# A change to a kernel

A Trainium2 kernel in raw Bass. Each change is traced through the code before it is run; then its result is given, and at the end why.

## The inputs

From the reference program:

~~~python
kernel_name = 'mk_early_fusion_d1_tok_img256_r4_0d6dc0'
~~~

The reference program's inputs, by name, type and shape:

~~~text
x: float32 [2, 64, 128, 64]
txt: float32 [2, 128, 64]
L0_tok_W: float32 [64, 1152]
L0_attn_W_qkv: float32 [64, 192]
L0_attn_b_qkv: float32 [192]
L0_attn_W_out: float32 [64, 64]
L0_attn_b_out: float32 [64]
L0_ffn_ln1_w: float32 [64]
L0_ffn_ln2_w: float32 [64]
L0_ffn_wq: float32 [64, 64]
L0_ffn_wk: float32 [32, 64]
L0_ffn_wv: float32 [32, 64]
L0_ffn_wo: float32 [64, 64]
L0_ffn_router_w: float32 [8, 64]
L0_ffn_w1: float32 [8, 170, 64]
L0_ffn_w2: float32 [8, 64, 170]
L0_ffn_w3: float32 [8, 170, 64]
~~~

## The kernel

This version passes the check below. Parts that the changes do not touch are left out, as marked.

~~~python
from contextlib import ExitStack
import concourse.bass as bass
from concourse import mybir
F32 = mybir.dt.float32
F32R = mybir.dt.float32r
BF16 = mybir.dt.bfloat16
U32 = mybir.dt.uint32
ALU = mybir.AluOpType
ACT = mybir.ActivationFunctionType
AX = mybir.AxisListType
P = 128
B, C, T, V = 2, 64, 128, 64
PATCH, STRIDE = 16, 8
NBLK = T // STRIDE + 1
NPATCH = T // STRIDE
NF = 2 * (PATCH // 2 + 1)
RUN = 4
TOK = V * NPATCH
TXT = 128
L = TOK + TXT
TILES = L // P
GT = 3
GROUPS = TILES // GT
NG = B * GROUPS
NT = B * TILES
GW = GT * P
NH, NKV, HD = 4, 2, 16
NE, HID = 8, 170
NCH = NE * HID
PAIRS = NE // 2
CUT = (0, 114, 226, 340)
CHUNKS = PAIRS * 3
HIDP = 114
WCOLS = 2 * NCH + NE
LN_SCALE = 2.0 ** 40
LN2_20 = 20 * 0.6931471805599453
# ... lines 37 to 42 stand in the diff
FOLDS = -(-C // FOLD)
SPLITS = 4
def chunk(c):
    return (c // 3) * 2 * HID + CUT[c % 3], CUT[c % 3 + 1] - CUT[c % 3]
# ... lines 47 to 54 stand in the diff
        items += [(stages[s - skew * i], n) for i, n in enumerate(groups) if 0 <= s - skew * i < len(stages)]
    return items
def merged(main, side):
    if not side:
        return list(main)
    order = [((i + 0.5) / len(main), 0, item) for i, item in enumerate(main)]
    order += [((i + 0.5) / len(side), 1, item) for i, item in enumerate(side)]
    return [item for _, _, item in sorted(order, key=lambda x: x[:2])]
def maxima_items(tiles):
    items, waiting = [], []
    for t in tiles:
        units = len(s1_units(t))
        for i in range(units):
            items.append(("max", t, i))
            if waiting and i in (1, 2):
                items.append((("row_turn", "row_put")[i - 1], waiting[0]))
        waiting = [t]
    return items + [("row_turn", waiting[0]), ("row_put", waiting[0])]
def attention_items(groups):
    items, tail = [], []
    for n in groups:
        steps = GT * (n % GROUPS) + GT
        for j in range(steps):
            items += [("score", n, j, h) for h in range(NH)]
            items[-2:-2] = [("weigh", n, j - 1)] if j else tail
            if j == 1 and tail:
# ... lines 81 to 86 stand in the diff
        order += [(first + (last - first) * (i + 0.5) / len(items), k + 1, item) for i, item in enumerate(items)]
    return [item for _, _, item in sorted(order, key=lambda x: x[:2])]
STAGES_TOKENS = [f"tap{i}" for i in range(2 * RUN)] + ["tok_copy", "tok_turn", "tok_place"]
STAGES_A = ["a_stats", "a_rstd", "a_norm", "a_turn", "a_xT", "a_qkv", "a_square", "a_r", "a_s4", "a_rq", "a_q2", "a_kv", "a_end"]
STAGES_KV = ["kv_sum", "kv_rsqrt", "kv_scale", "kv_turn", "kv_T", "kv_out", "kv_end"]
STAGES_B = ["b_mix", "b_h1", "b_rr", "b_norm", "b_turn", "b_hT", "b_proj", "b_copy", "b_rope", "b_split"] + [
    f"b_{what}{r}" for r in range(GT) for what in ("qk", "put")]
STAGES_ROW = ["row_turn", "row_put"]
STAGES_W = ["w_turn", "w_yT", "w_out", "w_x2", "w_rs", "w_norm", "w_ft", "w_fT", "w_route", "w_top", "w_exp", "w_weights"]
# ... lines 96 to 103 stand in the diff
    chains = (STAGES_ROW, STAGES_TOKENS, STAGES_A, STAGES_KV, STAGES_B, STAGES_W)
    chain_of = {k: chain for chain in chains for k in chain}
    done, holder, out = set(), {}, []
    def emit(item):
        if item in done:
            return
        kind, n = item[:2]
        chain = chain_of.get(kind, (kind,))
        i = chain.index(kind)
        if i:
            emit((chain[i - 1], n))
        if kind in FREED_BY and n >= 2:
# ... lines 116 to 125 stand in the diff
        done.add(item)
        out.append(item)
    for item in items:
        emit(item)
    return out
def plan():
    g = [list(range(GROUPS * b, GROUPS * b + GROUPS)) for b in range(B)]
    tiles = [list(range(GT * n, GT * n + GT)) for n in range(NG)]
    def batch(b, side_a=(), side_b=()):
        return merged(wave(g[b], STAGES_A, SKEW), side_a) + merged([(k, b) for k in STAGES_KV] + wave(g[b], STAGES_B, SKEW), side_b)
    order = [(k, 0) for k in STAGES_TOKENS] + batch(0, [(k, 1) for k in STAGES_TOKENS], [("split", i) for i in range(SPLITS + 1)])
    order += maxima_items(tiles[0])
    main = attention_items(g[0])
# ... lines 139 to 148 stand in the diff
            return ctx.enter_context(nc.sbuf_tensor(name, shape, dt))
        def sem(name):
            return ctx.enter_context(nc.semaphore(name))
        X = sb("X", [P, B, NBLK, RUN, V])
        early = sb("early", [P, 2 * NG * GW])
        xnT = early[0:C + 1, 0:NG * GW].rearrange("p (n q) -> p n q", n=NG)
        q2T = early[0:C, NG * GW:2 * NG * GW].rearrange("p (n q) -> p n q", n=NG)
# ... lines 156 to 158 left out
        cut = lambda first, k, pat, **kw: work[:, first * GT * C:(first + 2 * k) * GT * C].rearrange(pat, s=2, c=C, **kw)
# ... lines 160 to 165 left out
        WH = sb("WH", [P, WCOLS], F32R)
        WL = sb("WL", [P, WCOLS], F32R)
        W2 = sb("W2", [HIDP, CHUNKS, P])
# ... lines 169 to 177 left out
        bias = sb("bias", [P, 5])
        b_eps5, b_eps6, b_zero, b_20, b_eps11 = (bias[:, i:i + 1] for i in range(5))
# ... lines 180 to 193 left out
        H = sb("H", [P, NT, C])
# ... lines 195 to 199 left out
        yT = feat[0:C, :, :]
# ... lines 201 to 203 left out
        QT = sb("QT", [P, NH, NT * P], F32R)
        KT = sb("KT", [P, NKV, NT * P], F32R)
        VA = sb("VA", [P, NT, NKV, 32])
        MXC = sb("MXC", [P, NT, NH, 3])
        NM = sb("NM", [P, NT, NH])
        ML = sb("ML", [P, NT, NH, 2], F32R)
        Xf = X[:, :, :, :, :].rearrange("p b k r v -> p (b k r v)")
        WR = Xf[:, 0:WCOLS + 1]
        PR = Xf[:, 0:PRING * NH * GW].rearrange("p (s h q) -> p s h q", s=PRING, h=NH)
        yo = PRING * NH * GW
        YS = Xf[:, yo:yo + 2 * GW].rearrange("p (s q) -> p s q", s=2)
        YN = Xf[:, yo + 2 * GW:yo + 2 * GW + NT * C].rearrange("p (t h e) -> p t h e", h=NH, e=HD)
        FL = sb("FL", [P, 2, GT, 2, C], F32R)
        FT = sb("FT", [P, NG, GW], F32R)
        RL = sb("RL", [P, NT, NE])
        TOP = sb("TOP", [P, NT, NE])
        IDX = sb("IDX", [P, NT, NE], U32)
# ... lines 221 to 229 stand in the diff
            tok_done h_fm h_tp h_copied a_var a_rstd a_xn a_tp a_xT a_qk a_v a_sqr a_vc a_r a_q4 a_kk a_n2 a_rq a_q2n
            a_kv a_kvs a_q2tp a_q2T p_c p_rc p_kvs p_tp p_kvT p_kvo p_kvoS
            b_o b_h1 b_var b_rstd b_rr b_hn b_h2 b_tp b_hT b_q b_qkc b_rt b_hl b_qt b_qT b_kT
            s_done s_max s_nm s_ml s_mt s_mT st_done e_done m_done pv_done y_cp y_tp y_n
            w_tp w_yT w_o w_h w_ss w_rs w_fl w_ft w_fT w_r w_lg w_e w_wt
            m_a m_b m_s m_h m_y m_yw m_tr
            ve_chain ac_chain po_chain""".split()
        z = {n: sem(n) for n in names}
        block = ctx.enter_context(nc.Block())
        order = plan()
        def follow(stages):
            for kind, *args in order:
                if kind in stages:
                    stages[kind](*args)
        def linker(eng, chain):
            count = [0]
            def link(ins):
                count[0] += 1
                ins.then_inc(chain, 1)
                eng.wait_ge(chain, count[0])
            return link
        def bc(ap, shape):
            return ap.unsqueeze(len(ap.shape)).to_broadcast(shape)
        def tiles(n):
            return slice(GT * n, GT * n + GT)
        @block.sync
        def _(sp):
            full = FOLD * NF * (FOLDS - 1)
            sp.dma_start(dft_sb[:, :], dft).then_inc(z["s_wtok"], 16)
            sp.dma_start(Wt[:, 0:FOLDS - 1, :], w_tok[0:full, :].rearrange("(g p) c -> p g c", p=FOLD * NF)).then_inc(z["s_wtok"], 16)
            sp.dma_start(Wt[0:C * NF - full, FOLDS - 1, :], w_tok[full:C * NF, :]).then_inc(z["s_wtok"], 16)
            for b in range(B):
                loaded = (z["s_x0"], z["s_x1"])[b]
                xb = x[b].rearrange("c (k h r) v -> h c k r v", h=2, r=RUN)
                for h in range(2):
                    rows = slice(64 * h, 64 * h + 64)
                    sp.dma_start(X[rows, b, 0:NBLK - 1, :, :], xb[h]).then_inc(loaded, 16)
                    sp.dma_start(X[rows, b, NBLK - 1, :, :], x[b][:, T - 1:T, :].to_broadcast([C, RUN, V])).then_inc(loaded, 16)
            sp.wait_ge(z["tok_done"], 1)
            for h in range(2):
                sp.dma_start(WR[64 * h:64 * h + 64, :], w_exp).then_inc(z["s_wf"], 16)
# ... lines 271 to 277 stand in the diff
        def _(po):
            link = linker(po, z["po_chain"])
            po.memset(bias[:, 0:1], 1e-5)
            po.memset(bias[:, 1:2], 1e-6)
            po.memset(bias[:, 2:3], 0.0)
            po.memset(bias[:, 4:5], 1e-11)
            po.memset(bias[:, 3:4], LN2_20).then_inc(z["c_bias"], 1)
            link(po.memset(identb[:, :], 0.0))
            link(po.memset(maskb[:, :], 0.0))
            po.affine_select(out=identb[:, :], in_=identb[:, :], compare_op=ALU.not_equal, fill=1.0, base=0,
                             pattern=[[-1, P]], channel_multiplier=1).then_inc(z["c_bf"], 1)
            po.affine_select(out=maskb[:, :], in_=maskb[:, :], compare_op=ALU.is_ge, fill=NEG, base=0,
# ... lines 290 to 294 left out
            po.memset(QT[64:P, NH // 2:, :].bitcast(F32), 0.0).then_inc(z["w_rows"], 1)
            link(po.memset(KT[64:P, :, :].bitcast(F32), 0.0))
            po.memset(KT[64:66, :, :].bitcast(F32), 1.0).then_inc(z["w_ones"], 1)
            po.wait_ge(z["w_ones"], 1)
            def split(i):
# ... lines 300 to 302 left out
                if i < SPLITS:
                    po.tensor_scalar(part(WR, i), part(WR, i), WR[:, WCOLS:WCOLS + 1], None, ALU.mult).then_inc(z["w_mul"], 1)
                if i:
                    po.wait_ge(z["w_hi"], i)
                    po.tensor_tensor(part(WL, i - 1), part(WR, i - 1), part(WH, i - 1), ALU.subtract).then_inc(z["w_split"], 1)
            def a_q4(n):
# ... lines 309 to 312 left out
                po.tensor_tensor(Q4[:, n % 2, :, :], q, q, ALU.mult).then_inc(z["a_q4"], 1)
            def a_k(n):
                r = st[:, n, 21:27].rearrange("p (t two) -> p t two", two=2)
                k = QK2[:, n % 2, :, 1, :]
                po.wait_ge(z["a_r"], n + 1)
                if n >= 2:
                    po.wait_ge(z["a_kv"], n - 1)
                link(po.tensor_tensor(KK[:, n % 2, :, 0, :], k, bc(r[:, :, 1], [P, GT, C]), ALU.mult))
                po.tensor_tensor(KK[:, n % 2, :, 1, :], KK[:, n % 2, :, 0, :], KK[:, n % 2, :, 0, :], ALU.mult).then_inc(z["a_kk"], 1)
            def b_rope(n):
# ... lines 323 to 333 left out
                po.tensor_tensor(RT[:, s, 0], RT[:, s, 0], RT[:, s, 1], ALU.add).then_inc(z["b_rt"], 1)
            def max_split(t, i):
# ... lines 336 to 338 left out
                link(po.tensor_copy(ML[:, t, :, 0], NM[:, t, :]))
                po.tensor_tensor(ML[:, t, :, 1], NM[:, t, :], ML[:, t, :, 0], ALU.subtract).then_inc(z["s_ml"], 1)
            steps = [0]
            def causal(n, j, h):
                if h < NH - 1:
                    return
                steps[0] += 1
                if j >= GT * (n % GROUPS):
                    q0 = P * (j - GT * (n % GROUPS))
                    po.wait_ge(z["e_done"], NH * steps[0])
                    dia = PR[:, (steps[0] - 1) % PRING, :, q0:q0 + P]
                    po.affine_select(out=dia, in_=dia, compare_op=ALU.is_ge, fill=0.0, base=0,
                                     pattern=[[0, NH], [1, P]], channel_multiplier=-1).then_inc(z["m_done"], 1)
# ... lines 352 to 368 stand in the diff
            ac.dma_start(small[:, :], w_small).then_inc(z["s_wa"], 16)
            ac.dma_start(cst[:, :], consts).then_inc(z["s_cst"], 16)
            ac.dma_start(H[:, TILES - 1:NT:TILES, :], txt.rearrange("b p c -> p b c")).then_inc(z["s_txt"], 16)
            ac.wait_ge(z["c_bias"], 1)
            ac.preload_act_table_set("natural_log_exp_and_others")
            def rsqrt(dst, src, tmp, scale, eps):
                link(ac.activation(tmp, src, ACT.Ln, bias=eps, scale=scale))
                return ac.activation(dst, tmp, ACT.Exp, bias=b_zero, scale=-0.5)
            def rsqrt_tiny(dst, src, tmp, rows=P):
                link(ac.activation(tmp, src, ACT.Ln, bias=b_zero[0:rows], scale=LN_SCALE))
                return ac.activation(dst, tmp, ACT.Exp, bias=b_20[0:rows], scale=-0.5)
            def split(i):
                if i < SPLITS:
                    part = lambda w: w[:, WCOLS // SPLITS * i:WCOLS // SPLITS * (i + 1)]
                    ac.wait_ge(z["w_mul"], i + 1)
                    ac.activation(part(WH), part(WR), ACT.Copy).then_inc(z["w_hi"], 1)
            def tok_copy(b):
                ac.wait_ge(z["tok_done"], b + 1)
                for half in range(2):
                    rows = slice(C * half, C * half + C)
                    ac.activation(hfm[rows, :].rearrange("p (v k) -> p v k", k=NPATCH),
                                  bank[2][rows, :].rearrange("p (k v) -> p v k", k=NPATCH), ACT.Copy).then_inc(z["h_fm"], 1)
            def tok_place(b):
                ac.wait_ge(z["h_tp"], b + 1)
                ac.activation(H[:, TILES * b:TILES * b + 8, :].rearrange("p (h t) c -> p h t c", h=2),
                              bank[7][:, :].rearrange("p (t h c) -> p h t c", t=4, h=2), ACT.Copy).then_inc(z["h_copied"], 1)
            def a_stats(n):
                ac.wait_ge(z["a_var"], n + 1)
                rsqrt(st[:, n, 12:15], MV[:, n, :, 1], st[:, n, 9:12], 1.0, b_eps5).then_inc(z["a_rstd"], 1)
            def a_norm(n):
                ac.wait_ge(z["a_tp"], n + 1)
                ac.activation(xnT[0:C, n, :], bank[6][0:C, 0:GW], ACT.Copy).then_inc(z["a_xT"], 1)
            def a_qkv(n):
                if n == 0:
                    ac.wait_ge(z["c_ones"], 1)
                if n >= 2:
                    ac.wait_ge(z["a_q2n"], n - 1)
                    ac.wait_ge(z["a_kv"], n - 1)
# ... lines 407 to 409 left out
                ac.activation(V1[:, n % 2, :, 0:C], bank[6][:, 0:GT * C].rearrange("p (t c) -> p t c", c=C), ACT.Copy).then_inc(z["a_vc"], 1)
            def a_sums(n):
                ac.wait_ge(z["a_n2"], n + 1)
                rsqrt_tiny(st[:, n, 33:36], st[:, n, 27:30], st[:, n, 30:33]).then_inc(z["a_rq"], 1)
            def a_kv(n):
                ac.wait_ge(z["a_q2tp"], n + 1)
                ac.activation(q2T[:, n, :], bank[6][0:C, 0:GW], ACT.Copy).then_inc(z["a_q2T"], 1)
# ... lines 417 to 423 left out
            def b_turn(n):
                ac.wait_ge(z["b_tp"], n + 1)
                ac.activation(hnT[:, n % 2, :], bank[6][0:C, 0:GW], ACT.Copy).then_inc(z["b_hT"], 1)
            def b_qkv(n):
# ... lines 428 to 431 left out
                ac.activation(QKs[:, n % 2, :, :, :].rearrange("p t h e -> p t (h e)"), q[:, :, 0:96], ACT.Copy).then_inc(z["b_qkc"], 1)
                ac.activation(VA[:, tiles(n), :, 0:HD], q[:, :, 96:128].rearrange("p t (v e) -> p t v e", e=HD), ACT.Copy).then_inc(z["b_qkc"], 1)
            def b_put(t):
                ac.wait_ge(z["b_qt"], t + 1)
                ac.activation(QT[0:64, :, t * P:t * P + P], bank[6][0:64, :].rearrange("p (h q) -> p h q", h=NH), ACT.Copy).then_inc(z["b_qT"], 1)
            units = [0]
            def score(n, j, h):
                q0 = max(0, P * (j - GT * (n % GROUPS)))
                u = units[0]
                units[0] += 1
                step = u // NH
                if step >= PRING and h == 0:
                    ac.wait_ge(z["pv_done"], step - PRING + 1)
# ... lines 445 to 451 stand in the diff
                if n >= 2:
                    ac.wait_ge(z["y_tp"], n - 1)
# ... lines 454 to 482 stand in the diff
            ve.memset(QT[64:P, 0:NH // 2, :].bitcast(F32), 0.0).then_inc(z["w_rows"], 1)
            ve.memset(xnT[C:C + 1, :, :], 1.0)
            ve.wait_ge(z["s_cst"], 16)
            ve.tensor_copy(identr[:, :], ident)
# ... lines 487 to 499 left out
            ve.tensor_scalar(Wffn[:, :], Wffn[:, :], ln1_sb[:, 0:1], None, ALU.mult).then_inc(z["w_small"], 1)
            ve.wait_ge(z["wvo_ready"], 1)
            ve.tensor_tensor(WVO[:, :], bank[6][0:C + 1, P:P + C], bout[:, :], ALU.add).then_inc(z["wvo_done"], 1)
            def stats(n, done):
# ... lines 504 to 508 left out
                ins.then_inc(done, 1)
            def normalised(n, dst, rstd, done):
                for r in range(GT):
                    ins = ve.tensor_scalar(dst(r), H[:, GT * n + r, :], MV[:, n, r, 0:1], st[:, n, rstd + r:rstd + r + 1], ALU.subtract, ALU.mult)
                ins.then_inc(done, 1)
            def a_stats(n):
                ve.wait_ge(z["h_copied"], n // GROUPS + 1)
# ... lines 516 to 518 left out
            def a_norm(n):
                ve.wait_ge(z["a_rstd"], n + 1)
                normalised(n, lambda r: D[:, GT * n + r, :], 12, z["a_xn"])
            def a_r(n):
# ... lines 523 to 526 left out
                ve.reciprocal(r, r).then_inc(z["a_r"], 1)
            def a_s4(n):
                r = st[:, n, 21:27]
                ve.wait_ge(z["a_r"], n + 1)
                rq = r.rearrange("p (t two) -> p t two", two=2)[:, :, 0]
                ve.wait_ge(z["a_q4"], n + 1)
# ... lines 533 to 536 left out
            def a_q2(n):
                rq = st[:, n, 21:27].rearrange("p (t two) -> p t two", two=2)[:, :, 0]
                ve.wait_ge(z["a_rq"], n + 1)
# ... lines 540 to 545 left out
            def a_end(n):
                b, g = divmod(n, GROUPS)
                ve.wait_ge(z["a_kv"], n + 1)
# ... lines 549 to 554 left out
            def kv_sum(b):
                ve.wait_ge(z["a_kvs"], GROUPS * (b + 1))
                ve.tensor_scalar(kst[:, b, 0:1], KVA[C:P, b, C:C + 1], 1e-24, None, ALU.max).then_inc(z["p_c"], 1)
            def kv_scale(b):
                ve.wait_ge(z["p_rc"], b + 1)
                ve.tensor_scalar(KVS[:, b, :], KVA[0:C, b, 0:C], kst[:, b, 2:3], L ** -0.5, ALU.mult, ALU.mult).then_inc(z["p_kvs"], 1)
# ... lines 561 to 566 left out
            def b_out(n):
                ve.wait_ge(z["b_o"], n + 1)
                ve.tensor_tensor(H[:, tiles(n), :], H[:, tiles(n), :], bank[7][:, 0:GT * C].rearrange("p (t c) -> p t c", c=C), ALU.add).then_inc(z["b_h1"], 1)
# ... lines 570 to 578 left out
            def b_split(n):
# ... lines 580 to 583 left out
                link(ve.tensor_copy(HL[:, s, :, :, 0, :], RT[:, s, 0]))
                link(ve.tensor_tensor(HL[:, s, :, :, 1, :], RT[:, s, 0], HL[:, s, :, :, 0, :], ALU.subtract))
                for slot in range(2):
                    ve.tensor_copy(HL[:, s, :, 0:NH, 2 + slot, :], HL[:, s, :, 0:NH, 1 - slot, :])
                ve.tensor_copy(HL[:, s, :, NH:6, 2:4, :].rearrange("p t h a e -> p t h (a e)"),
                               HL[:, s, :, NH:6, 0:2, :].rearrange("p t h a e -> p t h (a e)")).then_inc(z["b_hl"], 1)
            def b_put(t):
                ve.wait_ge(z["b_qt"], t + 1)
                ve.tensor_copy(KT[0:64, :, t * P:t * P + P], bank[7][0:64, 0:NKV * P].rearrange("p (h q) -> p h q", h=NKV)).then_inc(z["b_kT"], 1)
            unit = [0]
            def row_max(t, i):
                h, k, w, _ = s1_units(t)[i]
# ... lines 596 to 608 stand in the diff
                rs = st[:, n, 40:52].rearrange("p (t h) -> p t h", t=GT)
                link(ve.reciprocal(rs, y[:, :, :, HD]))
                ve.tensor_tensor(YN[:, tiles(n), :, :], y[:, :, :, 0:HD], bc(rs, [P, GT, NH, HD]), ALU.mult).then_inc(z["y_n"], 1)
            def w_out(n):
                ve.wait_ge(z["w_o"], n + 1)
                link(ve.tensor_tensor(D[:, tiles(n), :], D[:, tiles(n), :], bank[7][:, 0:GT * C].rearrange("p (t c) -> p t c", c=C), ALU.add))
                for r in range(GT):
                    x2 = D[:, GT * n + r, :]
                    ins = ve.tensor_tensor_reduce(SQ[:, n % 2, r, :], x2, x2, 1.0, 0.0, ALU.mult, ALU.add, st[:, n, 27 + r:28 + r])
                ins.then_inc(z["w_ss"], 1)
            def w_norm(n):
                ve.wait_ge(z["w_rs"], n + 1)
# ... lines 621 to 625 left out
                if n >= 2:
                    ve.wait_ge(z["w_ft"], n - 1)
                link(ve.tensor_copy(FL[:, n % 2, :, 0, :], D[:, tiles(n), :]))
                ve.tensor_tensor(FL[:, n % 2, :, 1, :], D[:, tiles(n), :], FL[:, n % 2, :, 0, :], ALU.subtract).then_inc(z["w_fl"], 1)
            def w_route(n):
# ... lines 631 to 634 left out
                ve.tensor_tensor(RL[:, t3, :], lg, bc(st[:, n, 52:55], [P, GT, NE]), ALU.add).then_inc(z["w_lg"], 1)
            def w_weights(n):
# ... lines 637 to 641 left out
                link(ins)
                for t in range(GT * n, GT * n + GT):
                    ins = ve.max_index(IDX[:, t, :], TOP[:, t, :], RL[:, t, :])
                link(ins)
                ve.tensor_copy(IDF[:, t3, :], IDX[:, t3, 0:2])
                link(ve.tensor_tensor(st[:, n, 58:61], TOP[:, t3, 0], TOP[:, t3, 1], ALU.add))
                link(ve.scalar_tensor_tensor(out=st[:, n, 58:61], in0=st[:, n, 55:58], scalar=1e-9, in1=st[:, n, 58:61],
                                             op0=ALU.mult, op1=ALU.add))
                link(ve.reciprocal(st[:, n, 58:61], st[:, n, 58:61]))
                for t in range(GT * n, GT * n + GT):
                    ve.tensor_scalar(WA[:, t, :], iota, IDF[:, t, 0:1], TOP[:, t, 0:1], ALU.is_equal, ALU.mult)
                    ins = ve.tensor_scalar(WB[:, t, :], iota, IDF[:, t, 1:2], TOP[:, t, 1:2], ALU.is_equal, ALU.mult)
# ... lines 654 to 684 stand in the diff
            for i in range(FOLDS):
                k = min(FOLD, C - FOLD * i)
                for h in range(2):
                    ins = pe.matmul(bank[2 + i // 4][64 * h:64 * h + 64, (i % 4) * FOLD * PATCH:((i % 4) * FOLD + k) * PATCH], Wt[0:k * NF, i, :],
                                    dft_sb[0:k * NF, 0:k * PATCH], start=True, stop=True, tile_position=(0, 64 * h))
# ... lines 690 to 695 left out
            reader = {}
            def take(i, read, count):
                if i in reader:
                    pe.wait_ge(*reader[i])
                reader[i] = (z[read], count)
                return bank[i]
# ... lines 702 to 712 left out
            def tok_turn(b):
                pe.wait_ge(z["h_fm"], 2 * b + 2)
                dst = take(7, "h_copied", b + 1)
# ... lines 716 to 718 left out
            def turn(dst, src, done):
                for r in range(GT):
                    ins = pe.transpose(dst[0:C, P * r:P * r + P], src(r), ident)
                ins.then_inc(z[done], 1)
            def turn_split(dst, src):
                return pe.matmul(dst, src, identr[:, :], start=True, stop=True)
            def a_norm(n):
                pe.wait_ge(z["a_xn"], n + 1)
                turn(take(6, "a_xT", n + 1), lambda r: D[:, GT * n + r, :], "a_tp")
            def a_qkv(n):
                if n == 0:
                    pe.wait_ge(z["w_small"], 1)
                pe.wait_ge(z["a_xT"], n + 1)
                dst = take(7, "a_sqr", n + 1)
# ... lines 733 to 735 left out
                dst = take(6, "a_vc", n + 1)
# ... lines 737 to 739 left out
            def a_kv(n):
                pe.wait_ge(z["a_kk"], n + 1)
                pe.wait_ge(z["a_vc"], n + 1)
                dst = take(7, "a_kvs", n + 1)
# ... lines 744 to 746 left out
                ins.then_inc(z["a_kv"], 1)
                pe.wait_ge(z["a_q2n"], n + 1)
                turn(take(6, "a_q2T", n + 1), lambda r: Q2[:, n % 2, r, :], "a_q2tp")
            def kv_turn(b):
                pe.wait_ge(z["p_kvs"], b + 1)
                pe.transpose(take(6, "p_kvT", b + 1)[0:C, 0:C], KVS[:, b, :], ident[0:C, 0:C]).then_inc(z["p_tp"], 1)
            def kv_out(b):
                pe.wait_ge(z["p_kvT"], b + 1)
                pe.matmul(take(7, "p_kvoS", b + 1)[0:C, 0:C], KVST[:, b, :], Wout[:, :], start=True, stop=True).then_inc(z["p_kvo"], 1)
            def b_out(n):
                pe.wait_ge(z["p_kvoS"], n // GROUPS + 1)
                pe.wait_ge(z["a_q2T"], n + 1)
                dst = take(7, "b_h1", n + 1)
# ... lines 760 to 767 left out
            def b_qkv(n):
                pe.wait_ge(z["b_hT"], n + 1)
                dst = take(7, "b_qkc", 2 * n + 2)
# ... lines 771 to 773 left out
            def b_qk(t):
                pe.wait_ge(z["b_hl"], t // GT + 1)
                src = HL[:, t // GT % 2, t % GT].rearrange("p h a e -> p h (a e)")
                dst = take(6, "b_qT", t + 1)
                for h in range(NH):
                    turn_split(dst[0:64, P * h:P * h + P], src[:, h])
                dst = take(7, "b_kT", t + 1)
                for h in range(NKV):
                    ins = turn_split(dst[0:64, P * h:P * h + P], src[:, NH + h])
                ins.then_inc(z["b_qt"], 1)
            unit = [0]
            def row_max(t, i):
                b = t // TILES
                h, k, w, diag = s1_units(t)[i]
                u = unit[0]
                unit[0] += 1
                if u == 0:
                    pe.wait_ge(z["c_bf"], 2)
                    pe.wait_ge(z["w_ones"], 1)
                    pe.wait_ge(z["w_rows"], 2)
# ... lines 794 to 802 stand in the diff
                    ins = pe.matmul(o[:, w - P:w], identb[:, :], maskb[:, :], start=False, stop=True)
# ... lines 804 to 810 stand in the diff
            units = [0]
            steps = [0]
            diagonals = [0]
            def score(n, j, h):
                g = n % GROUPS
                q0 = max(0, P * (j - GT * g))
                key = (n // GROUPS) * L + P * j
                u = units[0]
# ... lines 819 to 835 stand in the diff
                    pe.wait_ge(z["m_done"], diagonals[0])
                for h in range(NH):
                    ins = pe.matmul(bank[5][32 * h:32 * h + 32, q0:GW], VA[:, (n // GROUPS) * TILES + j, h // 2, :],
                                    PR[:, i % PRING, h, q0:GW], start=(j == 0), stop=(j == GT * g + GT - 1), tile_position=(0, 32 * h))
                ins.then_inc(z["pv_done"], 1)
            def y_turn(n):
                pe.wait_ge(z["y_cp"], n + 1)
                dst = take(7, "y_n", n + 1)
                for r in range(GT):
                    ins = pe.transpose(dst[:, P * r:P * r + P], YS[:, n % 2, P * r:P * r + P], ident)
# ... lines 846 to 852 stand in the diff
                for r in range(GT):
                    ins = pe.matmul(dst[:, C * r:C * r + C], yT[:, n % 2, P * r:P * r + P], WoT[:, :], start=True, stop=True)
# ... lines 855 to 861 stand in the diff
            def w_route(n):
                if n == 0:
                    pe.wait_ge(z["w_split"], SPLITS)
                pe.wait_ge(z["w_fT"], n + 1)
                dst = take(7, "w_lg", n + 1)
                for r in range(GT):
                    for w, first in ((WH, True), (WL, False)):
                        ins = pe.matmul(dst[:, NE * r:NE * r + NE], FT[:, n, P * r:P * r + P], w[:, 2 * NCH:WCOLS], start=first, stop=not first)
# ... lines 870 to 911 stand in the diff
    import concourse.bacc as bacc
    from concourse.bass_utils import run_bass_kernel_spmd
    c = np.ascontiguousarray
    f = np.arange(PATCH // 2 + 1)[:, None] * np.arange(PATCH)[None, :] * (2 * np.pi / PATCH)
# ... lines 916 to 918 left out
    table = lambda a, b: np.concatenate([a, b], axis=1).reshape(TILES, P, HD).transpose(1, 0, 2).reshape(P, TILES * HD)
    consts = np.concatenate([np.eye(P), table(np.cos(angle), np.cos(angle)), table(-np.sin(angle), np.sin(angle)),
                             np.tile(np.arange(NE), (P, 1))], axis=1)
# ... lines 922 to 935 left out
    for i in range(CHUNKS):
        first, end = CUT[i % 3], CUT[i % 3 + 1]
# ... lines 938 to 948 left out
~~~

## The check

Each version is built for the chip and then run in the instruction-level simulator with its race detector on. The run must end, and the outputs must be finite and agree with the reference within bounds. A version can fail by a data race, a semaphore race, a deadlock, NaN or inf, wrong values, a read of memory that it has not written, or a refusal by the build. The simulator fills memory that was never written with NaN and refuses most reads of bytes that still belong to an earlier tile.

## Change 1, to the kernel above

~~~diff
--- before.py
+++ after.py
@@ -37,6 +37,7 @@
 NEG = -1e30
 PRING = 4
 HRING = 4
+YRING = 3
 MLAG = 2
 SKEW = 3
 FOLD = P // NF
@@ -47,8 +48,20 @@
 def s1_units(tile):
     n = (tile % TILES + 1) * P
     return [(h, k, min(512, n - k), k + 512 >= n) for k in range(0, n, 512) for h in range(NH)]
+MAX_WIDE = sum(len(s1_units(t)) for t in range(TILES + GT))
+SCORE_WIDE = NH * (sum(range(GT, TILES + 1, GT)) + GT)
 def s1_chunks(tile):
     return -(-(tile % TILES + 1) * P // 512)
+def max_bank(u):
+    return u % 2 if u < MAX_WIDE else 0
+def score_bank(u):
+    return 2 + (u % 3 if u < SCORE_WIDE else u % 2)
+def spare_bank(n):
+    return 6 if n < GROUPS else 5
+def expert_banks(u):
+    return (1, 4) if u < GROUPS * CHUNKS else (u % 2, 2 + u % 2)
+def pair_bank(v):
+    return 6 if v < GROUPS * PAIRS else 4 + v % 4
 def wave(groups, stages, skew):
     items = []
     for s in range(len(stages) + skew * (len(groups) - 1)):
@@ -81,6 +94,19 @@
                 items.append(("y_turn", n - 1))
         tail = [("weigh", n, steps - 1), ("y_copy", n)]
     return items + tail + [("y_turn", groups[-1])]
+def expert_items(group, last):
+    items = []
+    first, end = CHUNKS * group, CHUNKS * (last + 1)
+    for u in range(first, end + MLAG + 1):
+        if first <= u - 1 < end:
+            items.append(("gate", u - 1))
+        if u < end:
+            items.append(("hidden", u))
+        if u > first + MLAG and (u - MLAG) % 3 == 0:
+            items.append(("weight", (u - MLAG) // 3 - 1))
+        if first <= u - MLAG < end:
+            items.append(("combine", u - MLAG))
+    return items
 def spread(main, *sides):
     order = [((i + 0.5), 0, item) for i, item in enumerate(main)]
     for k, (first, last, items) in enumerate(sides):
@@ -96,8 +122,8 @@
 TAKES = {"tok_turn": {7: "tok_place"}, "a_turn": {6: "a_xT"}, "a_qkv": {6: "a_square", 7: "a_square"}, "a_kv": {6: "a_end", 7: "a_end"},
          "kv_turn": {6: "kv_T"}, "kv_out": {7: "kv_end"}, "b_mix": {7: "b_h1"}, "b_turn": {6: "b_hT"}, "b_proj": {7: "b_copy"},
          "b_qk0": {6: "b_put0", 7: "b_put0"}, "b_qk1": {6: "b_put1", 7: "b_put1"}, "b_qk2": {6: "b_put2", 7: "b_put2"},
-         "w_turn": {6: "w_yT"}, "w_out": {7: "w_x2"}, "w_ft": {6: "w_fT"}, "w_route": {7: "w_top"},
-         "row_turn": {6: "row_put"}, "y_turn": {7: None}}
+         "w_turn": {None: "w_yT"}, "w_out": {7: "w_x2"}, "w_ft": {None: "w_fT"}, "w_route": {7: "w_top"},
+         "row_turn": {7: "row_put"}, "y_turn": {7: None}}
 FREED_BY = {"a_square": "a_kv", "b_norm": "b_turn", "b_turn": "b_proj", "b_copy": "b_rope", "b_rope": "b_split", "b_split": "b_qk2",
             "w_turn": "w_out", "w_norm": "w_ft"}
 def settled(items):
@@ -116,10 +142,11 @@
             emit((FREED_BY[kind], n - 2))
         if kind == "b_qk0" and n:
             emit(("b_put2", n - 1))
-        for bank in TAKES.get(kind, {}):
+        taken = {spare_bank(n) if bank is None else bank: reader for bank, reader in TAKES.get(kind, {}).items()}
+        for bank in taken:
             if bank in holder:
                 emit(holder[bank])
-        for bank, reader in TAKES.get(kind, {}).items():
+        for bank, reader in taken.items():
             holder.pop(bank, None)
             if reader:
                 holder[bank] = (reader, n)
@@ -139,10 +166,11 @@
     at = [main.index(("score", n, 0, 0)) for n in range(GROUPS)]
     order += spread(main, (at[0], at[1] - 5, maxima_items(tiles[1])), (at[1] - 5, at[2] - 5, maxima_items(tiles[2])),
                     (0, len(main), batch(1)))
-    order += maxima_items(tiles[3])
-    order += spread(attention_items(g[1]), (at[0], at[1] - 5, maxima_items(tiles[4])), (at[1] - 5, at[2] - 5, maxima_items(tiles[5])),
-                    (at[2], len(main), wave(g[0], STAGES_W, SKEW)))
-    return settled(order + wave(g[1], STAGES_W, SKEW))
+    order += spread(maxima_items(tiles[3]), (0, len(maxima_items(tiles[3])), wave(g[0], STAGES_W, SKEW)))
+    main = attention_items(g[1]) + wave(g[1], STAGES_W, SKEW)
+    order += spread(main, (at[0], at[1] - 5, maxima_items(tiles[4])), (at[1] - 5, at[2] - 5, maxima_items(tiles[5])),
+                    (at[1], len(main), expert_items(0, GROUPS - 1)))
+    return settled(order + expert_items(GROUPS, NG - 1))
 def build(nc, x, txt, w_tok, w_small, w_exp, w_2, dft, consts, out):
     with ExitStack() as ctx:
         def sb(name, shape, dt=F32):
@@ -221,9 +249,9 @@
         IDF = sb("IDF", [P, NT, 2])
         WA = sb("WA", [P, NT, NE])
         WB = sb("WB", [P, NT, NE])
-        SI = Xf[0:HIDP, 0:HRING * GW].rearrange("p (s q) -> p s q", s=HRING)
-        HH = Xf[0:HIDP, HRING * GW:2 * HRING * GW].rearrange("p (s q) -> p s q", s=HRING)
-        YW = Xf[:, 2 * HRING * GW:2 * HRING * GW + 3 * NE * C].rearrange("p (s e c) -> p s e c", s=3, e=NE)
+        SI = early[0:HIDP, 0:HRING * GW].rearrange("p (s q) -> p s q", s=HRING)
+        HH = early[0:HIDP, HRING * GW:2 * HRING * GW].rearrange("p (s q) -> p s q", s=HRING)
+        YW = early[:, 2 * HRING * GW:(2 * HRING + YRING) * GW].rearrange("p (s t e c) -> p s t e c", s=YRING, t=GT, e=2)
         bank = [ctx.enter_context(nc.psum_tensor(f"bank{i}", [P, 512], F32)) for i in range(8)]
         names = """s_x0 s_x1 s_wtok s_cst s_wa s_wf s_w2 s_txt s_out
             g_ready g_done c_bf c_bias c_ones w_mul w_hi w_split w_small w_ones w_rows wvo_ready wvo_done
@@ -271,7 +299,7 @@
             sp.dma_start(W2[:, :, :], w_2).then_inc(z["s_w2"], 16)
             for n in range(NG):
                 b, g = divmod(n, GROUPS)
-                sp.wait_ge(z["m_tr"], GT * n + GT)
+                sp.wait_ge(z["m_tr"], PAIRS * (n + 1))
                 sp.dma_start(out[b, GW * g:GW * g + GW, :].rearrange("(t p) c -> p t c", p=P), H[:, tiles(n), :]).then_inc(z["s_out"], 16)
             sp.wait_ge(z["s_out"], 16 * NG)
         @block.gpsimd
@@ -352,17 +380,15 @@
             def w_norm(n):
                 po.wait_ge(z["w_ss"], n + 1)
                 po.tensor_tensor(H[:, tiles(n), :], H[:, tiles(n), :], D[:, tiles(n), :], ALU.add).then_inc(z["w_h"], 1)
-            follow({"split": split, "a_r": a_q4, "a_s4": a_k, "b_rope": b_rope, "max": max_split, "score": causal, "w_rs": w_norm})
-            for n in range(NG):
-                for r in range(GT):
-                    t = GT * n + r
-                    y = YW[:, t % 3]
-                    po.wait_ge(z["m_yw"], t + 1)
-                    link(po.tensor_tensor(y[:, 0:4, :], y[:, 0:4, :], y[:, 4:8, :], ALU.add))
-                    link(po.tensor_tensor(y[:, 0:2, :], y[:, 0:2, :], y[:, 2:4, :], ALU.add))
-                    link(po.tensor_tensor(y[:, 0, :], y[:, 0, :], y[:, 1, :], ALU.add))
-                    ins = po.tensor_tensor(H[:, t, :], H[:, t, :], y[:, 0, :], ALU.add)
-                    ins.then_inc(z["m_tr"], 1)
+            def add(v):
+                n = v // PAIRS
+                po.wait_ge(z["m_yw"], v + 1)
+                for e in range(2):
+                    ins = po.tensor_tensor(H[:, tiles(n), :], H[:, tiles(n), :], YW[:, v % YRING, :, e, :], ALU.add)
+                    if e == 0:
+                        link(ins)
+                ins.then_inc(z["m_tr"], 1)
+            follow({"weight": add, "split": split, "a_r": a_q4, "a_s4": a_k, "b_rope": b_rope, "max": max_split, "score": causal, "w_rs": w_norm})
         @block.scalar
         def _(ac):
             link = linker(ac, z["ac_chain"])
@@ -445,7 +471,7 @@
                 if u == 0:
                     ac.wait_ge(z["w_split"], SPLITS)
                 ac.wait_ge(z["st_done"], u + 1)
-                ac.activation(PR[:, step % PRING, h, q0:GW], bank[2 + u % 3][:, q0:GW], ACT.Exp,
+                ac.activation(PR[:, step % PRING, h, q0:GW], bank[score_bank(u)][:, q0:GW], ACT.Exp,
                               bias=b_zero, scale=HD ** -0.5).then_inc(z["e_done"], 1)
             def y_copy(n):
                 ac.wait_ge(z["pv_done"], units[0] // NH)
@@ -454,29 +480,26 @@
                 ac.activation(YS[:, n % 2, :], bank[5][:, 0:GW], ACT.Copy).then_inc(z["y_cp"], 1)
             def w_turn(n):
                 ac.wait_ge(z["w_tp"], n + 1)
-                ac.activation(yT[:, n % 2, :], bank[6][0:C, 0:GW], ACT.Copy).then_inc(z["w_yT"], 1)
+                ac.activation(yT[:, n % 2, :], bank[spare_bank(n)][0:C, 0:GW], ACT.Copy).then_inc(z["w_yT"], 1)
             def w_out(n):
                 ac.wait_ge(z["w_ss"], n + 1)
                 rsqrt(st[:, n, 33:36], st[:, n, 27:30], st[:, n, 30:33], 1 / C, b_eps6).then_inc(z["w_rs"], 1)
             def w_split(n):
                 ac.wait_ge(z["w_ft"], n + 1)
-                ac.activation(FT[:, n, :], bank[6][:, 0:GW], ACT.Copy).then_inc(z["w_fT"], 1)
+                ac.activation(FT[:, n, :], bank[spare_bank(n)][:, 0:GW], ACT.Copy).then_inc(z["w_fT"], 1)
             def w_route(n):
                 ac.wait_ge(z["w_lg"], n + 1)
                 ac.activation(RL[:, tiles(n), :], RL[:, tiles(n), :], ACT.Exp, bias=b_zero).then_inc(z["w_e"], 1)
-            follow({"split": split, "tok_copy": tok_copy, "tok_place": tok_place, "a_rstd": a_stats, "a_xT": a_norm, "a_square": a_qkv, "a_rq": a_sums,
+            def hidden(u):
+                m = chunk(u % CHUNKS)[1]
+                ac.wait_ge(z["m_a"], u + 1)
+                if u >= HRING:
+                    ac.wait_ge(z["m_h"], u - HRING + 1)
+                ac.activation(SI[0:m, u % HRING, :], bank[expert_banks(u)[0]][0:m, 0:GW], ACT.Silu, bias=b_zero[0:m]).then_inc(z["m_s"], 1)
+            follow({"hidden": hidden, "split": split, "tok_copy": tok_copy, "tok_place": tok_place, "a_rstd": a_stats, "a_xT": a_norm, "a_square": a_qkv, "a_rq": a_sums,
                     "a_end": a_kv, "kv_rsqrt": kv, "b_rr": b_out, "b_hT": b_turn, "b_copy": b_qkv,
                     "b_put0": lambda n: b_put(GT * n), "b_put1": lambda n: b_put(GT * n + 1), "b_put2": lambda n: b_put(GT * n + 2),
                     "score": score, "y_copy": y_copy, "w_yT": w_turn, "w_rs": w_out, "w_fT": w_split, "w_exp": w_route})
-            u = 0
-            for n in range(NG):
-                for c in range(CHUNKS):
-                    m = chunk(c)[1]
-                    ac.wait_ge(z["m_a"], u + 1)
-                    if u >= HRING:
-                        ac.wait_ge(z["m_h"], u - HRING + 1)
-                    ac.activation(SI[0:m, u % HRING, :], bank[u % 2][0:m, 0:GW], ACT.Silu, bias=b_zero[0:m]).then_inc(z["m_s"], 1)
-                    u += 1
         @block.vector
         def _(ve):
             link = linker(ve, z["ve_chain"])
@@ -596,13 +619,13 @@
                 u = unit[0]
                 unit[0] += 1
                 ve.wait_ge(z["s_done"], u + 1)
-                ve.tensor_reduce(MXC[:, t, h, k // 512:k // 512 + 1], bank[u % 2][:, 0:w], AX.X, ALU.max, negate=True).then_inc(z["s_max"], 1)
+                ve.tensor_reduce(MXC[:, t, h, k // 512:k // 512 + 1], bank[max_bank(u)][:, 0:w], AX.X, ALU.max, negate=True).then_inc(z["s_max"], 1)
                 if i == len(s1_units(t)) - 1:
                     ve.wait_ge(z["s_max"], unit[0])
                     ve.tensor_reduce(NM[:, t, :], MXC[:, t, :, 0:s1_chunks(t)], AX.X, ALU.min).then_inc(z["s_nm"], 1)
             def row_put(t):
                 ve.wait_ge(z["s_mt"], t + 1)
-                ve.tensor_copy(QT[64:66, :, t * P:t * P + P], bank[6][0:2, :].rearrange("p (h q) -> p h q", h=NH)).then_inc(z["s_mT"], 1)
+                ve.tensor_copy(QT[64:66, :, t * P:t * P + P], bank[7][0:2, :].rearrange("p (h q) -> p h q", h=NH)).then_inc(z["s_mT"], 1)
             def y_turn(n):
                 ve.wait_ge(z["y_tp"], n + 1)
                 y = bank[7][:, 0:GT * P].rearrange("p (t h e) -> p t h e", t=GT, h=NH)
@@ -654,31 +677,28 @@
                 link(ins)
                 link(ve.tensor_tensor(WA[:, t3, :], WA[:, t3, :], WB[:, t3, :], ALU.add))
                 ve.tensor_tensor(WA[:, t3, :], WA[:, t3, :], bc(st[:, n, 58:61], [P, GT, NE]), ALU.mult).then_inc(z["w_wt"], 1)
-            follow({"a_stats": a_stats, "a_norm": a_norm, "a_r": a_r, "a_s4": a_s4, "a_q2": a_q2, "a_end": a_end,
+            def gate(u):
+                m = chunk(u % CHUNKS)[1]
+                ve.wait_ge(z["m_s"], u + 1)
+                ve.wait_ge(z["m_b"], u + 1)
+                if u >= HRING:
+                    ve.wait_ge(z["m_y"], u - HRING + 1)
+                ve.tensor_tensor(HH[0:m, u % HRING, :], SI[0:m, u % HRING, :], bank[expert_banks(u)[1]][0:m, 0:GW], ALU.mult).then_inc(z["m_h"], 1)
+            def weight(v):
+                n, pair = divmod(v, PAIRS)
+                if pair == 0:
+                    ve.wait_ge(z["w_wt"], n + 1)
+                ve.wait_ge(z["m_y"], 3 * (v + 1))
+                if v >= YRING:
+                    ve.wait_ge(z["m_tr"], v - YRING + 1)
+                y = bank[pair_bank(v)][:, 0:GW].rearrange("p (t e c) -> p t e c", t=GT, e=2)
+                ve.tensor_tensor(YW[:, v % YRING], y, bc(WA[:, tiles(n), 2 * pair:2 * pair + 2], [P, GT, 2, C]), ALU.mult).then_inc(z["m_yw"], 1)
+            follow({"gate": gate, "weight": weight, "a_stats": a_stats, "a_norm": a_norm, "a_r": a_r, "a_s4": a_s4, "a_q2": a_q2, "a_end": a_end,
                     "kv_sum": kv_sum, "kv_scale": kv_scale, "kv_T": kv_T, "kv_end": kv_end,
                     "b_h1": b_out, "b_norm": b_norm, "b_split": b_split,
                     "b_put0": lambda n: b_put(GT * n), "b_put1": lambda n: b_put(GT * n + 1), "b_put2": lambda n: b_put(GT * n + 2),
                     "max": row_max, "row_put": row_put, "y_turn": y_turn,
                     "w_x2": w_out, "w_norm": w_norm, "w_top": w_route, "w_weights": w_weights})
-            ve.wait_ge(z["w_wt"], NG)
-            def weighted(t):
-                ve.wait_ge(z["m_y"], CHUNKS * (t // GT + 1))
-                if t >= 3:
-                    ve.wait_ge(z["m_tr"], t - 2)
-                ve.tensor_tensor(YW[:, t % 3], bank[4 + t % 4][:, :].rearrange("p (e c) -> p e c", c=C), bc(WA[:, t, :], [P, NE, C]),
-                                 ALU.mult).then_inc(z["m_yw"], 1)
-            for u in range(NG * CHUNKS):
-                n, c = divmod(u, CHUNKS)
-                m = chunk(c)[1]
-                ve.wait_ge(z["m_s"], u + 1)
-                ve.wait_ge(z["m_b"], u + 1)
-                if u >= HRING:
-                    ve.wait_ge(z["m_y"], u - HRING + 1)
-                ve.tensor_tensor(HH[0:m, u % HRING, :], SI[0:m, u % HRING, :], bank[2 + u % 2][0:m, 0:GW], ALU.mult).then_inc(z["m_h"], 1)
-                if n and MLAG <= c + 1 < MLAG + GT:
-                    weighted(GT * (n - 1) + c + 1 - MLAG)
-            for r in range(GT):
-                weighted(GT * (NG - 1) + r)
         @block.tensor
         def _(pe):
             pe.wait_ge(z["s_wtok"], 48)
@@ -794,9 +814,7 @@
                 if i == 0:
                     pe.wait_ge(z["b_qT"], t + 1)
                     pe.wait_ge(z["b_kT"], t + 1)
-                if u >= 2:
-                    pe.wait_ge(z["s_max"], u - 1)
-                o = bank[u % 2]
+                o = take(max_bank(u), "s_max", u + 1)
                 k0 = b * L + k
                 ins = pe.matmul(o[:, 0:w], QT[:, h, t * P:t * P + P], KT[:, h // 2, k0:k0 + w], start=True, stop=not diag)
                 if diag:
@@ -804,7 +822,7 @@
                 ins.then_inc(z["s_done"], 1)
             def row_turn(t):
                 pe.wait_ge(z["s_ml"], t + 1)
-                dst = take(6, "s_mT", t + 1)
+                dst = take(7, "s_mT", t + 1)
                 for h in range(NH):
                     ins = turn_split(dst[0:2, P * h:P * h + P], ML[:, t, h, :])
                 ins.then_inc(z["s_mt"], 1)
@@ -819,17 +837,15 @@
                 units[0] += 1
                 if j == 0 and h == 0:
                     pe.wait_ge(z["s_mT"], GT * n + GT)
-                if u >= 3:
-                    pe.wait_ge(z["e_done"], u - 2)
-                pe.matmul(bank[2 + u % 3][:, q0:GW], KT[:, h // 2, key:key + P], QT[:, h, GW * n + q0:GW * n + GW],
+                pe.matmul(take(score_bank(u), "e_done", u + 1)[:, q0:GW], KT[:, h // 2, key:key + P], QT[:, h, GW * n + q0:GW * n + GW],
                           start=True, stop=True).then_inc(z["st_done"], 1)
             def weigh(n, j):
                 g = n % GROUPS
                 q0 = max(0, P * (j - GT * g))
                 i = steps[0]
                 steps[0] += 1
-                if j == 0 and n:
-                    pe.wait_ge(z["y_cp"], n)
+                if j == 0:
+                    take(5, "y_cp", n + 1)
                 pe.wait_ge(z["e_done"], NH * (i + 1))
                 if j >= GT * g:
                     diagonals[0] += 1
@@ -846,7 +862,7 @@
                 ins.then_inc(z["y_tp"], 1)
             def w_turn(n):
                 pe.wait_ge(z["y_n"], n + 1)
-                turn(take(6, "w_yT", n + 1), lambda r: YN[:, GT * n + r, :, :].rearrange("p h e -> p (h e)"), "w_tp")
+                turn(take(spare_bank(n), "w_yT", n + 1), lambda r: YN[:, GT * n + r, :, :].rearrange("p h e -> p (h e)"), "w_tp")
             def w_out(n):
                 pe.wait_ge(z["w_yT"], n + 1)
                 dst = take(7, "w_ss", n + 1)
@@ -855,7 +871,7 @@
                 ins.then_inc(z["w_o"], 1)
             def w_split(n):
                 pe.wait_ge(z["w_fl"], n + 1)
-                dst = take(6, "w_fT", n + 1)
+                dst = take(spare_bank(n), "w_fT", n + 1)
                 for r in range(GT):
                     ins = turn_split(dst[:, P * r:P * r + P], FL[:, n % 2, r, :, :].rearrange("p a c -> p (a c)"))
                 ins.then_inc(z["w_ft"], 1)
@@ -870,42 +886,34 @@
                 ins.then_inc(z["w_r"], 1)
             def tap_of(i):
                 return lambda b: tap(b, i)
+            def hidden(u):
+                n, c = divmod(u, CHUNKS)
+                c0, m = chunk(c)
+                for i, base, done, read in zip(expert_banks(u), (0, NCH), ("m_a", "m_b"), ("m_s", "m_h")):
+                    dst = take(i, read, u + 1)
+                    for w, first in ((WH, True), (WL, False)):
+                        ins = pe.matmul(dst[0:m, 0:GW], w[:, base + c0:base + c0 + m], FT[:, n, :], start=first, stop=not first)
+                    ins.then_inc(z[done], 1)
+            def combine(u):
+                n, c = divmod(u, CHUNKS)
+                m = chunk(c)[1]
+                v = u // 3
+                lo, hi = ((0, C), (0, P), (C, P))[c % 3]
+                if u == 0:
+                    pe.wait_ge(z["s_w2"], 16)
+                dst = take(pair_bank(v), "m_yw", v + 1) if c % 3 == 0 else bank[pair_bank(v)]
+                pe.wait_ge(z["m_h"], u + 1)
+                for r in range(GT):
+                    ins = pe.matmul(dst[:, P * r + lo:P * r + hi], HH[0:m, u % HRING, P * r:P * r + P], W2[0:m, c, lo:hi],
+                                    start=(c % 3 == 0 and r == 0), stop=(c % 3 == 2 and r == GT - 1), skip_group_check=True)
+                ins.then_inc(z["m_y"], 1)
             stages = {f"tap{i}": tap_of(i) for i in range(2 * RUN)}
-            stages.update({"tok_turn": tok_turn, "a_turn": a_norm, "a_qkv": a_qkv, "a_kv": a_kv, "kv_turn": kv_turn, "kv_out": kv_out,
+            stages.update({"hidden": hidden, "combine": combine, "tok_turn": tok_turn, "a_turn": a_norm, "a_qkv": a_qkv, "a_kv": a_kv, "kv_turn": kv_turn, "kv_out": kv_out,
                            "b_mix": b_out, "b_turn": b_turn, "b_proj": b_qkv,
                            "b_qk0": lambda n: b_qk(GT * n), "b_qk1": lambda n: b_qk(GT * n + 1), "b_qk2": lambda n: b_qk(GT * n + 2),
                            "max": row_max, "row_turn": row_turn, "score": score, "weigh": weigh, "y_turn": y_turn,
                            "w_turn": w_turn, "w_out": w_out, "w_ft": w_split, "w_route": w_route})
             follow(stages)
-            pe.wait_ge(z["s_w2"], 16)
-            pe.wait_ge(z["w_lg"], NG)
-            def hidden(n, c, u):
-                c0, m = chunk(c)
-                for k, (base, dst, sem_) in enumerate(((0, bank[u % 2], z["m_a"]), (NCH, bank[2 + u % 2], z["m_b"]))):
-                    if u >= 2:
-                        pe.wait_ge((z["m_s"], z["m_h"])[k], u - 1)
-                    for w, first in ((WH, True), (WL, False)):
-                        ins = pe.matmul(dst[0:m, 0:GW], w[:, base + c0:base + c0 + m], FT[:, n, :], start=first, stop=not first)
-                    ins.then_inc(sem_, 1)
-            def combine(n, c, u):
-                m = chunk(c)[1]
-                pair, k = divmod(c, 3)
-                lo, hi = ((0, C), (0, P), (C, P))[k]
-                pe.wait_ge(z["m_h"], u + 1)
-                for r in range(GT):
-                    t = GT * n + r
-                    if c == 0 and t >= 4:
-                        pe.wait_ge(z["m_yw"], t - 3)
-                    ins = pe.matmul(bank[4 + t % 4][:, P * pair + lo:P * pair + hi], HH[0:m, u % HRING, P * r:P * r + P], W2[0:m, c, lo:hi],
-                                    start=(c == 0), stop=(c == CHUNKS - 1), skip_group_check=True)
-                ins.then_inc(z["m_y"], 1)
-            todo = [(n, c, CHUNKS * n + c) for n in range(NG) for c in range(CHUNKS)]
-            for i, item in enumerate(todo):
-                hidden(*item)
-                if i >= MLAG:
-                    combine(*todo[i - MLAG])
-            for item in todo[-MLAG:]:
-                combine(*item)
 def kernel(x, txt, L0_tok_W, L0_attn_W_qkv, L0_attn_b_qkv, L0_attn_W_out, L0_attn_b_out, L0_ffn_ln1_w, L0_ffn_ln2_w,
            L0_ffn_wq, L0_ffn_wk, L0_ffn_wv, L0_ffn_wo, L0_ffn_router_w, L0_ffn_w1, L0_ffn_w2, L0_ffn_w3):
     import numpy as np
~~~

### Trace

1. The hunks in diff order:
   - Constants and helpers: `YRING = 3`, `max_bank`, `score_bank`, `spare_bank`, `expert_banks`, `pair_bank`.
   - `expert_items`: the schedule of gate, hidden, weight and combine.
   - `TAKES` and `settled`: `w_turn`/`w_ft` move to `spare_bank(n)`, `row_turn` to bank 7.
   - `plan`: FFN routing and experts are interleaved with batch 1's attention.
   - Buffers: `SI`, `HH`, `YW` move from `Xf` to `early`; YW becomes [P, 3, 3, 2, 64].
   - Sync: the output waits for `m_tr` at `PAIRS * (n + 1)`.
   - Pool: `add(v)` replaces the tree sum; it touches H, YW, m_yw, m_tr.
   - Scalar: computed banks, `hidden` stage (SI, m_a, m_s, m_h).
   - Vector: `gate` (HH) and `weight` (YW, WA, m_y, m_tr, m_yw).
   - Tensor: `take` replaces hand waits; `hidden` and `combine` become stages.

2. Sizes. TILES = 9, GROUPS = 3, NG = 6, GW = 384, CHUNKS = 12, PAIRS = 4. `early` has 2·6·384 = 4608 columns. SI takes 0:1536, HH 1536:3072, YW 3072:4224. One YW slot is 3·2·64 = 384 = GW. Everything fits and SBUF does not grow.

3. Can SI, HH or YW overwrite live `xnT` or `q2T`? `batch(1)` is spread through attention of batch 0, and experts start at `at[1]` of the following attention. PE has issued its printed `early` readers before the first expert matmul. The Trainium skill states that matmuls start and complete in program order, so m_a, m_b and m_y follow those reads. ACT waits m_a, DVE waits m_b or m_y. This closes for the printed users. Lines 156-158 are left out.

4. Narrowing of banks. `s1_units` gives 4 units for local tiles 0-3, 8 for 4-7, 12 for 8: 60 per batch, so `MAX_WIDE` = 60 + 12 = 72. Maxima of groups 4 and 5 use bank 0 alone. `SCORE_WIDE` = 4·(3+6+9+3) = 84, so group 4 onward scores in banks 2 and 3. Experts u < 36 take banks 1 and 4, pairs v < 12 bank 6. Experts begin at group 4's first score. The user kinds of each bank are separated, and every change of owner passes through `take`, which waits on the last reader: bank 4 goes from e_done to m_h, bank 6 from w_fT to m_yw.

5. Bank 5. Later `weigh` steps write it without `take`; can `w_turn(3)` land inside such a group? `main` puts `wave(g[1], STAGES_W, SKEW)` after all attention items. `take(5, "y_cp", n + 1)` registers the reader, and `take(spare_bank(n), "w_yT", ...)` waits for y_cp. Closed.

6. Bank 7 with `row_turn`: `"row_turn": {7: "row_put"}` matches `take(7, "s_mT", t + 1)` and the DVE read of `bank[7][0:2, :]`. `settled` emits the holder's reader before the next taker, so a reader is not queued behind what waits for it.

7. Does the expert schedule deadlock? u = 0: hidden 0. u = 1: gate 0, hidden 1. u = 2: gate 1, hidden 2, combine 0. u = 5: gate 4, hidden 5, weight 0, combine 3. Weight 0 waits m_y >= 3, supplied by combines 0, 1, 2 issued at u = 2, 3, 4. `hidden(5)` waits m_s and m_h at 5, supplied by hidden 4 and gate 4. ACT's SI ring waits m_h >= 2 at u = 5. The last trip of the first call is u = 38: weight 11 after combine 35 at u = 37. The second call starts at 36; u = 38 fails `u > first + MLAG`, and u = 41 gives weight 12. All 24 pairs appear once. No cycle.

8. `combine` accumulation. `start` is set only for c % 3 == 0 and r == 0. The Trainium skill's PSUM page says that clears the bits of the whole bank on the written quadrants. Regions r = 1, 2 and the upper 64 columns then overwrite at first touch and add later. The first matmul in the bank is the only clearing one. The three chunks cover 0:64, 0:128, 64:128. Values close.

9. Data before hidden: FT[n] is covered because PE's `w_route(n)` waits w_fT earlier in its stream, and WH/WL by the w_split wait at n = 0. W2 has `pe.wait_ge(z["s_w2"], 16)` at u = 0. WA has the w_wt wait.

10. YW ring. `weight(v)` waits m_tr >= v − 2 before reusing slot v % 3; the user of that slot was add(v − 3), which brings m_tr to v − 2. Closed. Both e halves precede that increment in Pool order, and e = 0 is waited on explicitly by the link.

11. Pool's new reads of H:
   `po.wait_ge(z["m_yw"], v + 1)`, then for e = 0 and 1 `H[:, tiles(n), :] = H[:, tiles(n), :] + YW[...]`, with `link(ins)` only for e == 0; e = 1 gets `ins.then_inc(z["m_tr"], 1)`.
   For v = 12 (n = 3, pair 0): e0 writes H tiles 9-11, the link waits, e1 reads and writes them and brings m_tr to 13. For v = 13, the same tiles: Pool waits m_yw >= 14, then e0 reads H. Does m_yw = 14 imply m_tr = 13? `weight(13)` waits m_tr >= 13 − 3 + 1 = 11, and m_y >= 42 from PE, whose combines wait m_h and m_yw only. Neither includes m_tr 13. No path leads from add(12)'s e1 write to add(13)'s e0 read or write of H.

12. Could another Pool wait cover it? In the interleaved phase, `max_split` may place a link in between. The tail `expert_items(GROUPS, NG - 1)` holds only gate, hidden, weight and combine, and Pool follows only `weight` there. Between adds 12 and 13 there is therefore nothing but the m_yw wait. The same holds for 13→14, 14→15 and in groups 4 and 5.

13. Does program order on Pool suffice? The Trainium skill's GPSIMD page says completion does not hold back the next Pool instruction; its named stale read is across cores, and here each core touches its own partitions, so silicon may well give right sums. The check looks for accesses that nothing orders, though. The kernel treats same-engine dependencies as needing waits: `link(po.memset(KT[64:P, :, :]...))` before the overlapping memset, the link in `a_k`, every link of the removed tree sum, and `ve.wait_ge(z["a_r"], n + 1)` on DVE's own increment. The removed code never returned to the same H tile; it updated `H[:, t, :]` once. The new code updates a group in four adds, and three boundaries per group lack the wait.

14. The output DMA waits m_tr 4(n + 1), after the last add of the group. Closed. Ordering of `w_norm`'s H write before the first add rests on left-out DVE lines and is not judged.

15. Weighing: banks, rings, schedule and arithmetic close. The one open dependency is H from add(v)'s e = 1 to add(v + 1)'s e = 0, unordered by semaphores on every schedule in the tail. The forecast is a data race reported on H; the remaining doubt is whether the detector accepts Pool's program order.

Verdict before the run: it fails with a data race (chance of passing: 27 in 100).

### Result

The version failed with a data race.

~~~text
RaceCondition: Single-core race (core 0)
READ(H) without proper synchronization with prior op WRITE(H) which is Pool instruction #121, but this READ is only synchronized with Pool instructions through #120.
Prior Instruction I-305 :  PL TensorTensor wait:S[po_chain]>=34 out=[dt.float32@H_set:[[1152, 128], [1, 192]]] in=[dt.float32@H_set:[[1152, 128], [1, 192]], dt.float32@early_set+3136:[[4608, 128], [128, 3], [1, 64]]] op=AluOpType.add  update:S[m_tr]++1
Current Instruction I-309 :  PL TensorTensor wait:S[m_yw]>=2 out=[dt.float32@H_set:[[1152, 128], [1, 192]]] in=[dt.float32@H_set:[[1152, 128], [1, 192]], dt.float32@early_set+3456:[[4608, 128], [128, 3], [1, 64]]] op=AluOpType.add  update:S[po_chain]++1
~~~

## Trying a fix

Step 11 names the fault. I-305 is add(0)'s e = 1 write of H, which raises m_tr to 1; I-309 is add(1)'s e = 0 read, which waits only m_yw >= 2. The repair is to make add(v) wait for m_tr >= v.

~~~diff
--- before.py
+++ after.py
@@ -383,4 +383,6 @@
             def add(v):
                 n = v // PAIRS
+                if v:
+                    po.wait_ge(z["m_tr"], v)
                 po.wait_ge(z["m_yw"], v + 1)
                 for e in range(2):
~~~

The e = 1 add of pair v - 1 brings m_tr to v, so the new wait orders its H write before both accesses of pair v. Adds run in rising v, so the count is always supplied by an earlier Pool instruction and no cycle arises. Space is unchanged. The remaining risk is a second fault that the first report hid, in the later bank changes or in left-out users of early; the traced ones close, so passing is likely. Chance of passing: 86 in 100.

The patched version passed the check.

The run confirms that the one added wait clears the reported race and that the forecast's other risks did not show; the patched version was not run on a chip. The patch cures the fault. At v = 4, 8, 12, 16 and 20 it also orders adds on different H tiles, which the fault does not need. Waiting at the end of `add` on its own `m_tr` increment would do as well.

## Why change 1 failed

The deciding rule comes from the message: a Pool read of what a Pool write left needs a semaphore path or an explicit drain, and program order is not enough. Before the change, this loop updated each H tile once, after linked sums, so it had no such pair on H.

Harm on a chip is unclear. Both sums start at partition 0, so each Q7 core rereads its own partitions, while the Trainium skill's measured stale read is across different cores.

The trace in hindsight. The trace's forecast was right. Step 11 decided it, by following e = 1 of one add to e = 0 of the next.

One statement in step 11 is false: that PE's combines "wait m_h and m_yw only". The first combine of pair 13 takes bank 5 (4 + 13 % 4), whose previous taker in the printed code is `w_split(5)`, so it waits `w_fT`. That still brings no `m_tr`.

Steps 12 and 15 placed the certain gap in the tail, but the reported pair is already `add(0)` and `add(1)`, so no link protected it in the interleaved phase. Step 15's doubt about Pool's program order is settled for the checker. Step 3 was limited by left-out lines, and step 14 left one order unjudged; the patched version's pass shows no race there.

To carry over. When a loop on Pool, Vector or Scalar is changed to update the same SBUF tile on successive calls, check that a semaphore path leads from the last write of one call to the next call's read of the tile, or that an explicit drain stands between them. A wait on the producer of the other operand orders it only if that producer's signal itself comes after that write.
